# A change to a kernel

A Trainium2 kernel in raw Bass. Each change is traced through the code before it is run; then its result is given, and at the end why.

## The inputs

From the reference program:

~~~python
kernel_name = 'mk_xattn_ffn_d2_seqx_r8_c8e7ea'
~~~

The reference program's inputs, by name, type and shape:

~~~text
x: float32 [8, 128, 256]
ctx_2048: float32 [8, 128, 256]
L0_xattn_ssm_kernel: float32 [16, 256]
L0_xattn_D: float32 [16]
L0_ffn_Wr: float32 [256, 8]
L0_ffn_Wg: float32 [8, 256, 256]
L0_ffn_Wu: float32 [8, 256, 256]
L0_ffn_Wd: float32 [8, 256, 256]
L1_xattn_theta_w: float32 [64, 128]
L1_xattn_theta_b: float32 [64]
L1_xattn_phi_w: float32 [64, 128]
L1_xattn_phi_b: float32 [64]
L1_xattn_g_w: float32 [64, 128]
L1_xattn_g_b: float32 [64]
L1_xattn_ln_gamma: float32 [64, 256]
L1_xattn_ln_beta: float32 [64, 256]
L1_xattn_out_w: float32 [128, 64]
L1_xattn_out_b: float32 [128]
L1_ffn_gate_w: float32 [32, 256]
L1_ffn_w11: float32 [32, 128, 256]
L1_ffn_w33: float32 [32, 128, 256]
L1_ffn_w22: float32 [32, 256, 128]
L1_ffn_sw1: float32 [256, 256]
L1_ffn_sw2: float32 [256, 256]
L1_ffn_sw3: float32 [256, 256]
~~~

## The kernel

This version passes the check below. Parts that the changes do not touch are left out, as marked.

~~~python
from contextlib import ExitStack
import concourse.bass as bass
from concourse import mybir
P = 128
B, S, D = 8, 128, 256
TOK = B * S
KB = D // P
HALF = TOK // 2
HEADS, HD = 16, 8
PAIRS = HD * HD
KPAD = P - 1 + D + 1
UP_W = 2 * D
LAT = 64
E0, UNITS0 = 8, 16
E1, UNITS1 = 32, 34
GROUPS, GSIZE, TOPG, TOPK1 = 8, 4, 4, 6
ROUTE_SCALE = 2.5
SWIGLU_LIMIT = 7.0
EPS = 1e-5
TILES, TILE = (3, 2), (104, 112)
CHUNK = tuple(c * t for c, t in zip(TILES, TILE))
# ... lines 22 to 42 stand in the diff
    ACT = mybir.ActivationFunctionType
# ... lines 44 to 46 left out
        base = t[:]
        return bass.AP(base.tensor, base.offset + offset, [list(base.ap[0])] + [list(d) for d in dims])
    with ExitStack() as stack:
        def sb(name, shape, dt=f32):
            return stack.enter_context(nc.sbuf_tensor(name, shape, dt))
        def sem(name):
            return stack.enter_context(nc.semaphore(name))
        x_sb = sb("x_sb", [P, B, D])
        h_sb = sb("h_sb", [P, B, D])
        ctx_sb = sb("ctx_sb", [P, B, D])
        ident = sb("ident", [P, P])
# ... lines 58 to 70 left out
        up_raw = [sb(f"up_raw{i}", [P, UP_W]) for i in range(4)]
        down_raw = [sb(f"down_raw{i}", [P, D]) for i in range(4)]
        w_hi = [sb(f"w_hi{i}", [P, UP_W], f32r) for i in range(2)]
        w_lo = [sb(f"w_lo{i}", [P, UP_W], f32r) for i in range(2)]
        yT = sb("yT", [P, KB, TOK])
# ... lines 76 to 88 left out
        mask = sb("mask", [P, B, E1])
        rank = [sb(f"rank{i}", [P, B, 16 + E1]) for i in range(2)]
        nth = sb("nth", [P, B, E1])
        cum = [sb(f"cum{i}", [P, 4 + B, E1]) for i in range(2)]
        cend = [sb(f"cend{i}", [P, 16 + E1]) for i in range(2)]
        past = sb("past", [1, MAXC[1] + 2 - FIXED_CHUNKS[1], E1])
        before = sb("before", [P, P])
        ones = sb("ones", [P, P])
        slot_f = sb("slot_f", [P, B, E1])
        pick = [sb(f"pick{i}", [P, B, E1]) for i in range(2)]
        slot_k = sb("slot_k", [P, B])
        slot_i = sb("slot_i", [P, TOPK1, B], i32)
        chunk_no = sb("chunk_no", [1, MAXC[1] + 2])
        expert_f = sb("expert_f", [1, MAXC[1] + 2])
        extra_f = sb("extra_f", [1, MAXC[1] + 2])
        is_last = sb("is_last", [1, MAXC[1] + 2])
# ... lines 105 to 123 stand in the diff
        theta_b = sb("theta_b", [LAT, 1])
# ... lines 125 to 139 left out
        spread = sb("spread", [LAT, B])
        veps2 = sb("veps2", [LAT, B])
        rstd2 = sb("rstd2", [LAT, B])
        shift2 = sb("shift2", [LAT, B])
# ... lines 144 to 154 stand in the diff
        ctxr_sb = scoped("ctxr_sb", [P, KB, B, P])
# ... lines 156 to 166 left out
        up_copy = [scoped(f"up_copy{i}", [P, HALF]) for i in range(2)]
        silu_g = [scoped(f"silu_g{i}", [P, HALF]) for i in range(2)]
        hid = [scoped(f"hid{i}", [P, HALF]) for i in range(2)]
# ... lines 170 to 175 left out
        banks = stack.enter_context(nc.psum_tensor("banks", [P, 8 * 512], f32))
        bank = [banks[:, i * 512:(i + 1) * 512] for i in range(8)]
# ... lines 178 to 188 left out
        att_turned, q_copied = sem("att_turned"), sem("q_copied")
        kv_made, conv_done, prod_made, head_done = sem("kv_made"), sem("conv_done"), sem("prod_made"), sem("head_done")
        x_added = sem("x_added")
        hT_turned, hT_hi_made, hT_lo_made = sem("hT_turned"), sem("hT_hi_made"), sem("hT_lo_made")
        rw_hi_made, rw_split = sem("rw_hi_made"), sem("rw_split")
        lgT_done, lgT_copied, mask_made, ranked = sem("lgT_done"), sem("lgT_copied"), sem("mask_made"), sem("ranked")
        cum_made = sem("cum_made")
        nth_made, pool_step = sem("nth_made"), sem("pool_step")
        table_made, h_staged, slots_made = (sem(n) for n in ("table_made", "h_staged", "slots_made"))
        rows_sent = [sem(f"rows_sent{k}") for k in range(TOPK1)]
        s_u_copied = sem("s_u_copied")
        rows_init = sem("rows_init")
# ... lines 201 to 209 stand in the diff
                self.down_in = [sem(f"down_in{n}_{i}") for i in range(4)]
                self.rows_in = [sem(f"rows_in{n}_{i}") for i in range(4 // UPE[n])]
                self.sent = [sem(f"sent{n}_{i}") for i in range(4 // UPE[n])]
# ... lines 213 to 218 left out
        th_done, th_copied, ph_done, ph_copied, gx_done, gx_copied = (sem(n) for n in (
            "th_done", "th_copied", "ph_done", "ph_copied", "gx_done", "gx_copied"))
# ... lines 221 to 226 left out
        z_made, zg_made, zb_made, relu_made, w_done, ctx_added = (sem(n) for n in (
            "z_made", "zg_made", "zb_made", "relu_made", "w_done", "ctx_added"))
        out_done = sem("out_done")
        pre_in = sem("pre_in")
# ... lines 231 to 237 stand in the diff
        def chunk_of(n, i, r, ahead):
# ... lines 239 to 268 left out
        def wait_normed(eng, k, batches):
            eng.wait_ge(normed[1], 6 * k + min(batches, 4) + max(batches - 6, 0))
            if batches > 4:
# ... lines 272 to 286 stand in the diff
            if is_pre(n, c):
                return pre_in, 32 * PRES
# ... lines 289 to 296 left out
        PARTS = ((2, 4), (2, 2, 2, 2, 4, 4))
        def used(n, k):
            return sum(PARTS[0][:-1]) * n + sum(PARTS[n][:k])
# ... lines 300 to 306 stand in the diff
            sp.dma_start(skip_col[:], skip_d).then_inc(filt_in, 16)
            sp.dma_start(x_sb[:, 4:8], x_d[4:8].rearrange("b s d -> s b d")).then_inc(x_in[1], 16)
            sp.dma_start(ctxr_sb[:, 0], ctxr_d[0]).then_inc(ctxr_in, 16)
            sp.dma_start(ctxr_sb[:, 1], ctxr_d[1]).then_inc(ctxr_in, 16)
            sp.wait_ge(filt_summed, 1)
            sp.dma_start(filt_s, filt_row[:]).then_inc(filt_out, 16)
            sp.wait_ge(filt_out, 16)
            def load_toeplitz(h):
                src = bass.AP(filt_s.tensor, filt_s.offset + h * KPAD, [[1, P], [1, D]])
                sp.dma_start(toep[h % TOEPS][:], src).then_inc(toep_in[h % TOEPS], 16)
# ... lines 317 to 336 stand in the diff
                f, upe = ffns[n], UPE[n]
                if n == 1:
# ... lines 339 to 359 stand in the diff
                    if isinstance(i, int):
                        c = chunk_of(n, i, r, 0)[0]
                        return c, c + ahead, c + ahead
                    if last:
                        t = r // upe
# ... lines 365 to 376 stand in the diff
                    sp.dma_start(dst, src).then_inc(done, 16)
                for r in range(4):
                    load(up_raw[r][:], of_unit(up_d, r // upe, r % upe), f.up_in[r])
                for r in range(2 * n, 4):
                    load(down_raw[r][:], of_unit(down_d, r // upe, r % upe), f.down_in[r])
                for c in range(2 // upe):
# ... lines 383 to 389 stand in the diff
                def step(i, r, first, last):
# ... lines 391 to 443 left out
        def _(pool):
# ... lines 445 to 476 left out
            nc.gpsimd.affine_select(out=before[:], in_=ones[:], compare_op=ALU.is_gt, fill=0.0, base=0,
                                    pattern=[[1, P]], channel_multiplier=-1)
# ... lines 479 to 509 stand in the diff
                while far < ne:
                    pool.wait_ge(pool_step, pool_count[0])
                    nc.gpsimd.tensor_tensor(rank[1 - at][:, :, 16:16 + ne], rank[at][:, :, 16:16 + ne],
                                            rank[at][:, :, 16 - far:16 - far + ne], ALU.add).then_inc(pool_step, 1)
# ... lines 514 to 522 stand in the diff
                        if k == 0:
# ... lines 524 to 530 stand in the diff
                        return
# ... lines 532 to 538 left out
                    for t in range(TILES[n]):
                        nc.gpsimd.indirect_dma_start(
                            out=y_s[n], out_offset=bass.IndirectOffsetOnAxis(ap=place[slot][0:TILE[n], t:t + 1], axis=0),
                            in_=y_sb[slot][0:TILE[n], t, :], in_offset=None, bounds_check=TOPK[n] * TOK - 1,
                            oob_is_err=False).then_inc(f.sent[slot], 16)
                def step(i, r, first, last):
                    if not (first and r == 0):
                        send(i, r, -1)
# ... lines 547 to 552 stand in the diff
                    nc.gpsimd.tensor_tensor(x_sb[:], x_sb[:], ctx_sb[:], ALU.add).then_inc(ctx_added, 1)
# ... lines 554 to 575 left out
        def _(act):
# ... lines 577 to 589 left out
            def load_table(func, place):
                nc.scalar.activation(idle[:, place:place + 1], ident[0:1, 0:1], func)
# ... lines 592 to 597 left out
            for c in range(4):
                act.wait_ge(att_turned, c + 1)
                for blk in range(KB):
                    src = bank[c][:].rearrange("p (b k h i) -> p k b h i", b=2, k=KB, i=HD)[:, blk]
# ... lines 602 to 615 stand in the diff
                    act.wait_ge(hT_turned, 4 * n + c + 1)
                    half, k = c // 2, c % 2
# ... lines 618 to 626 left out
                else:
# ... lines 628 to 656 stand in the diff
                        act.wait_ge(f.xT_turned, c + 1)
                        par = cslot % 2
# ... lines 659 to 691 left out
                turns = run_steps(act, n, step)
# ... lines 693 to 698 stand in the diff
                    nc.scalar.activation(thT[0:LAT, 2 * c:2 * c + 2].rearrange("p b t -> p (b t)"), bank[c][0:LAT, :],
# ... lines 700 to 747 left out
        def _(dve):
            count = [0]
            def link(ins):
                count[0] += 1
                ins.then_inc(dve_step, 1)
                dve.wait_ge(dve_step, count[0])
# ... lines 754 to 789 left out
            def add_banks(turned, wait, first_bank, added=0):
                for c in range(4):
                    dve.wait_ge(turned, wait + c)
                    dst = x_sb[:, 2 * c:2 * c + 2].rearrange("p b d -> p (b d)")
                    ins = nc.vector.tensor_tensor(dst, dst, bank[first_bank + c][:], ALU.add)
                    ins.then_inc(x_added, 1)
                    if added:
                        statistics(c, added)
                        norm_step(1, c)
# ... lines 799 to 827 left out
            for h in range(HEADS):
# ... lines 829 to 837 stand in the diff
                    if far < 4:
                        link(ins)
                ins.then_inc(cum_made, 1)
            for n in range(2):
# ... lines 842 to 871 left out
                else:
# ... lines 873 to 913 left out
# ... lines 914 to 920 stand in the diff
                within = bank[7][:, 0:B * ne].rearrange("p (b e) -> p b e", e=ne)
# ... lines 922 to 930 left out
                link(nc.vector.scalar_tensor_tensor(out=jump[:, 0:ne], in0=before_e, scalar=float(CHUNK[n]),
                                                    in1=jump_row[n][:], op0=ALU.mult, op1=ALU.add))
# ... lines 933 to 939 stand in the diff
                    ahead, per_turn, added = 2 // UPE[n], PER_TURN[n], float(ADDED[n])
# ... lines 941 to 969 left out
                    link(nc.vector.scalar_tensor_tensor(out=experts_i[n][:, 0:count], in0=extra[:, ahead:],
                                                        scalar=float(ne), in1=expert[:, 0:count], op0=ALU.mult,
# ... lines 972 to 1005 stand in the diff
                        dve.wait_ge(f.x_hi_made, c + 1)
                        par = cslot % 2
# ... lines 1008 to 1017 left out
                    nc.vector.tensor_tensor(w_lo[slot % 2][:], up_home(n, c, slot), w_hi[slot % 2][:].bitcast(f32),
# ... lines 1019 to 1024 stand in the diff
# ... lines 1025 to 1044 left out
                for k in range(TOPK[n]):
                    parts = PARTS[n][k]
                    w = B // parts
                    for i in range(parts):
                        dve.wait_ge(y_in_done[k % 3][i], y_loaded(n, k, i))
# ... lines 1050 to 1055 stand in the diff
                        if n == 0 and k == last_k:
# ... lines 1057 to 1146 left out
        def _(pe):
# ... lines 1148 to 1177 left out
            def three_passes(out, w, xs, start, stop):
                (wh, wl), (xh, xl) = w, xs
                nc.tensor.matmul(out, wh, xh, start=start, stop=False)
                nc.tensor.matmul(out, wh, xl, start=False, stop=False)
                return nc.tensor.matmul(out, wl, xh, start=False, stop=stop)
            for n in range(2):
# ... lines 1184 to 1202 left out
                for b in range(B):
                    if b % 4 == 0:
                        pe.wait_ge(lgT_copied, 2 * n + b // 4 + 1)
                    last = nc.tensor.transpose(bank[6][:, b * 2 * ne:(b + 1) * 2 * ne],
# ... lines 1207 to 1257 stand in the diff
                        return
# ... lines 1259 to 1281 left out
                def down(i, r, ahead):
# ... lines 1283 to 1290 left out
                    for t in range(TILES[n]):
                        last = nc.tensor.matmul(y_home(n, cslot % 2, t),
                                                hid[slot % 2][:, t * TILE[n]:(t + 1) * TILE[n]], down_home(n, c, slot),
                                                start=first_unit and t % 2 == 0, stop=last_unit and t in (1, TILES[n] - 1),
                                                skip_group_check=True)
                    last.then_inc(f.down_done, 1)
# ... lines 1297 to 1302 stand in the diff
                    if first_unit and not (isinstance(c, int) and c < back):
                        pe.wait_ge(f.x_split, c - back + 1)
                    turn_rows(i, r, 2)
                def step(i, r, first, last):
                    if first:
                        if n == 0 and r == 2:
# ... lines 1309 to 1314 stand in the diff
                        ahead_of(r, lambda t: turn_later(i, t))
# ... lines 1316 to 1322 left out
                if n == 1:
                    continue
                pe.wait_ge(par_in, 160)
                pe.wait_ge(ctx_in, 16)
                pe.wait_ge(f.hid_made, 4 * turns)
                for c in range(4):
                    nc.tensor.matmul(bank[c][0:LAT, :], theta_sb[:],
                                     ctx_sb[:, 2 * c:2 * c + 2].rearrange("p b t -> p (b t)"), start=True, stop=True)\
                        .then_inc(th_done, 1)
# ... lines 1332 to 1418 left out
    def halves(w):
        return w.reshape(-1, D, KB, P).transpose(0, 2, 1, 3).reshape(-1, D, P)
# ... lines 1421 to 1444 left out
    ins = [nc.dram_tensor(f"in_{k}", a.shape, mybir.dt.from_np(a.dtype), kind="ExternalInput").ap()
           for k, a in arrays.items()]
# ... lines 1447 to 1453 left out
~~~

## The check

Each version is built for the chip and then run in the instruction-level simulator with its race detector on. The run must end, and the outputs must be finite and agree with the reference within bounds. A version can fail by a data race, a semaphore race, a deadlock, NaN or inf, wrong values, a read of memory that it has not written, or a refusal by the build. The simulator fills memory that was never written with NaN and refuses most reads of bytes that still belong to an earlier tile. The race detector takes semaphore waits and drains, with what follows from them, as order. Queue order serves between TensorE's matmuls and transposes, except in the row-tile case below; on another engine it does not order a compute instruction's write after an earlier compute instruction's read, whatever the distance. It also counts as data races, when nothing orders them, two engines on one PSUM bank and 32-partition quadrant, reads included; two matmuls from different row tiles of one tiling mode into one bank and quadrant; and two Pool instructions in which different Q7 cores both read or both write the same 16 partitions, the cores being counted from each operand's start partition. A wait on an engine's compute instruction covers its earlier compute instructions. Most reads of SBUF or PSUM bytes last written under another tensor's name are refused, padding included.

## Change 1, to the kernel above

~~~diff
--- before.py
+++ after.py
@@ -22,21 +22,37 @@
 TOPK = (2, TOPK1)
 EXPERTS = (E0, E1)
 UPE = (2, 1)
-MAXC = tuple(-(-(TOK * k // c + e) * u // 4) * 4 // u for k, e, u, c in zip(TOPK, EXPERTS, UPE, CHUNK))
+DENSE = (2, 4)
+SPARSE = tuple(e - d for e, d in zip(EXPERTS, DENSE))
+MAXC = tuple(-(-(TOK * k // c + e) * u // 4) * 4 // u for k, e, u, c in zip(TOPK, SPARSE, UPE, CHUNK))
 ROW0 = (0, MAXC[0] * CHUNK[0])
 PER_TURN = tuple(4 // u for u in UPE)
-ADDED = tuple(e - t for e, t in zip(EXPERTS, PER_TURN))
-PRE = ((0, 0), (11, 23))
+ADDED = tuple(e - t for e, t in zip(SPARSE, PER_TURN))
+PRE = ((0, 0), (11, 11 + 4))
 PRES = PRE[1][1] - PRE[1][0]
 FIXED_CHUNKS = tuple(a - t for a, t in zip(ADDED, PER_TURN))
 BUFS = 3
-EARLY, INIT1 = 24, 12
+EARLY, INIT1 = 24, 8
 TOEPS = 4
 ROW = D + 4
 NOWHERE = 1 << 24
+OUTSIDE = 1 << 22
 LOWEST = -3.0e38
 TAKEN = 9.0
 PAD = -5.0
+UNITS, HALVES, SUMS = [], [], []
+for n in range(2):
+    units, halves, sums = [], [], []
+    for e in ([] if n == 0 else [None]) + list(range(DENSE[n])):
+        parts = 2 if e is None or n == 0 else 1
+        for half in range(2):
+            halves += [(len(units) + p, half, len(sums), p == 0, p == parts - 1) for p in range(parts)]
+            sums.append((e, half))
+        units += [(e, p) for p in range(parts)]
+    UNITS.append(units)
+    HALVES.append(halves)
+    SUMS.append(sums)
+SHARED = 2
 def build(nc, x_d, ctx_d, ctxr_d, filt_d, skip_d, wr_d, up0_d, down0_d, theta_d, theta_b_d, phi_d, phi_b_d, g_d, g_b_d,
           gamma_d, beta_d, outw_d, outb_d, gate_d, up1_d, down1_d, out_d, filt_s, rows_s, y0_s, y1_s):
     f32, f32r, i32 = mybir.dt.float32, mybir.dt.float32r, mybir.dt.int32
@@ -105,19 +121,22 @@
         ends_f = sb("ends_f", [1, E1])
         last_f = sb("last_f", [1, 1])
         shift_f = sb("shift_f", [1, 1])
-        main_row = [sb(f"main_row{i}", [P, e]) for i, e in enumerate(EXPERTS)]
-        jump_row = [sb(f"jump_row{i}", [P, e]) for i, e in enumerate(EXPERTS)]
+        main_row = [sb(f"main_row{i}", [P, e]) for i, e in enumerate(SPARSE)]
+        jump_row = [sb(f"jump_row{i}", [P, e]) for i, e in enumerate(SPARSE)]
         jump = sb("jump", [P, E1])
-        ids = sb("ids", [P, TOPK1 - BUFS, B], i32)
+        ids = sb("ids", [P, TOPK1, B])
+        missing = sb("missing", [P, B])
         experts_i = [sb(f"experts_i{i}", [1, MAXC[1]], i32) for i in range(2)]
         more_f = sb("more_f", [1, 1])
         more_i = [sb(f"more_i{i}", [1, 1], i32) for i in range(2)]
         staged = sb("staged", [P, B, BUFS, ROW])
-        pre_own = sb("pre_own", [P, PRES - 4, 3 * D])
+        dense_hi = [sb(f"dense_hi{i}", [P, UP_W], f32r) for i in range(4)]
+        dense_lo = [sb(f"dense_lo{i}", [P, UP_W], f32r) for i in range(4)]
+        dense_down = [sb(f"dense_down{i}", [P, D]) for i in range(4)]
         empty = sb("empty", [P, ROW])
         yT_rows = yT[:].rearrange("p k t -> p (k t)").rearrange("p (b d) -> p b d", d=D)
         y_in = [h_sb[:], yT_rows] + [staged[:, :, k, 0:D] for k in range(BUFS)]\
-            + [pre_own[:].rearrange("p e w -> p (e w)")[:, 0:B * D].rearrange("p (b d) -> p b d", d=D)]
+            + [ctx_sb[:]]
         theta_sb = sb("theta_sb", [P, LAT])
         phi_sb = sb("phi_sb", [P, LAT])
         gw_sb = sb("gw_sb", [P, LAT])
@@ -144,11 +163,9 @@
         avg = sb("avg", [LAT, LAT])
         thT = sb("thT", [P, B, D])
         def pre_home(e):
-            own, e = PRES - 4, e - PRE[1][0]
-            if e < own:
-                return pre_own[:, e]
-            flat = (ctx_sb, thT)[(e - own) // 2][:].rearrange("p b d -> p (b d)")
-            return flat[:, (e - own) % 2 * 3 * D:((e - own) % 2 + 1) * 3 * D]
+            e = e - PRE[1][0]
+            flat = (ctx_sb, thT)[e // 2][:].rearrange("p b d -> p (b d)")
+            return flat[:, e % 2 * 3 * D:(e % 2 + 1) * 3 * D]
         scope = stack.enter_context(ExitStack())
         def scoped(name, shape, dt=f32):
             return scope.enter_context(nc.sbuf_tensor(name, shape, dt))
@@ -201,9 +218,10 @@
         logits_done, act_gate_in, act_gate_out = sem("logits_done"), sem("act_gate_in"), sem("act_gate_out")
         y_in_done = [[sem(f"y_in_done{k}_{i}") for i in range(4 if k else 2)] for k in range(3)]
         y_in_used = sem("y_in_used")
-        s_up_in, s_w_hi, s_w_split, s_g_done, s_u_done, s_silu, s_hid, s_down, yT_copied, y_turned = (sem(n) for n in (
-            "s_up_in", "s_w_hi", "s_w_split", "s_g_done", "s_u_done", "s_silu", "s_hid", "s_down", "yT_copied",
-            "y_turned"))
+        s_up_in, s_w_hi, s_w_split, s_g_done, s_u_done, s_silu, s_hid, s_down, dense_in, sum_added = (
+            sem(n) for n in (
+                "s_up_in", "s_w_hi", "s_w_split", "s_g_done", "s_u_done", "s_silu", "s_hid", "s_down", "dense_in",
+                "sum_added"))
         class Ffn:
             def __init__(self, n):
                 self.up_in = [sem(f"up_in{n}_{i}") for i in range(4)]
@@ -231,7 +249,7 @@
         block = stack.enter_context(nc.Block())
         up_d, down_d, y_s = [up0_d, up1_d], [down0_d, down1_d], [y0_s, y1_s]
         MAXT = [MAXC[n] * UPE[n] // 4 for n in range(2)]
-        MINT = [EXPERTS[n] * UPE[n] // 4 for n in range(2)]
+        MINT = [SPARSE[n] * UPE[n] // 4 for n in range(2)]
         FIXED = [MINT[n] - 2 for n in range(2)]
         def step_slot(i, r, ahead):
             return (r + ahead) % 4, i + (r + ahead) // 4
@@ -272,15 +290,30 @@
                 eng.wait_ge(normed[0], 2 * k + min(batches - 4, 2))
         def gate_up(n, r):
             if n == 0:
-                return bank[2 * r], bank[2 * r + 1]
-            return bank[r][:, 0:CHUNK[1]], bank[r][:, CHUNK[1]:2 * CHUNK[1]]
+                return bank[4 - 2 * r], bank[5 - 2 * r]
+            return bank[4 + r][:, 0:CHUNK[1]], bank[4 + r][:, CHUNK[1]:2 * CHUNK[1]]
         def turned(n, par):
             if n == 0:
-                return banks[:, 4 * 512:6 * 512].rearrange("p (k c) -> p k c", k=KB)[:, :, 0:CHUNK[0]]
-            return bank[2 + par][:, 0:KB * CHUNK[1]].rearrange("p (k c) -> p k c", k=KB)
+                return banks[:, 6 * 512:8 * 512].rearrange("p (k c) -> p k c", k=KB)[:, :, 0:CHUNK[0]]
+            return bank[6 + par][:, 0:KB * CHUNK[1]].rearrange("p (k c) -> p k c", k=KB)
         def y_home(n, par, t):
-            first = 6 * 512 if n == 0 else (4 + par) * 512
+            first = par * 512 * n
             return banks[0:TILE[n], first + t * D:first + (t + 1) * D]
+        def count_of(table, n):
+            return sum(len(t) for t in table[:n])
+        def raw_home(n, u):
+            if n == 1 and u >= SHARED:
+                return up_raw[2 + u % 2][:]
+            return up_raw[u][:]
+        def split_home(n, u):
+            if n == 1 and u < SHARED:
+                return w_hi[u][:], w_lo[u][:]
+            return dense_hi[u - SHARED * n][:], dense_lo[u - SHARED * n][:]
+        def sum_down(n, u):
+            return down_raw[u][:] if n == 1 and u < SHARED else dense_down[u - SHARED * n][:]
+        def sum_home(half, b):
+            first = half * 1024 + b * D
+            return banks[:, first:first + D]
         def is_pre(n, c):
             return isinstance(c, int) and PRE[n][0] <= c < PRE[n][1]
         def weights_in(f, n, kind, c, slot, filled):
@@ -300,7 +333,7 @@
         def y_loaded(n, k, i):
             return 16 * sum(1 for m in range(n + 1) for j in range(k % 3, (k if m == n else TOPK[m] - 1) + 1, 3)
                             if i < PARTS[m][j])
-        X_ATT0, X_FFN0, X_ATT1, X_END = 4, 8, 12, 20
+        X_ATT0, X_FFN0, X_ATT1, X_END = 4, 8, 12, 16
         @block.sync
         def _(sp):
             sp.dma_start(filt_row[:], filt_d).then_inc(filt_in, 16)
@@ -317,20 +350,36 @@
             for h in range(TOEPS):
                 load_toeplitz(h)
             sp.dma_start(ctx_sb[:], ctx_d.rearrange("b s d -> s b d")).then_inc(ctx_in, 16)
+            def load_dense(n, units):
+                for u in units:
+                    e, part = UNITS[n][u]
+                    second = n == 1 and u >= SHARED + 2
+                    sp.dma_start(raw_home(n, u), (up0_d, up1_d)[n][e * UPE[n] + part])                        .then_inc(s_up_in if second else dense_in, 16)
+            def load_dense_down(n):
+                for u, (e, part) in enumerate(UNITS[n]):
+                    if e is not None:
+                        sp.dma_start(sum_down(n, u), (down0_d, down1_d)[n][e * UPE[n] + part]).then_inc(dense_in, 16)
+            def zero_y(n):
+                for k in range(min(DENSE[n], TOPK[n])):
+                    sp.dma_start((y0_s, y1_s)[n][k * TOK:(k + 1) * TOK].rearrange("(b p) d -> p b d", p=P),
+                                 empty[:, 0:D].unsqueeze(1).to_broadcast([P, B, D])).then_inc(rows_init, 16)
+            load_dense(0, range(len(UNITS[0])))
+            load_dense_down(0)
             chunk_rows = [rows_s[ROW0[n]:ROW0[n] + MAXC[n] * CHUNK[n]] for n in range(2)]
             rows_v = [chunk_rows[n].rearrange("(c p) w -> p c w", p=TILE[n]) for n in range(2)]
             def empty_rows(n, chunk, count):
                 sp.dma_start(rows_v[n][:, chunk * TILES[n]:(chunk + count) * TILES[n]],
                              empty[0:TILE[n]].unsqueeze(1).to_broadcast([TILE[n], count * TILES[n], ROW]))\
                     .then_inc(rows_init, 16)
-            INIT = MAXC[0] // (HEADS // 2 - 1)
             sp.wait_ge(pool_made, EMPTY_MADE)
             for i in range(1, HEADS // 2):
                 for h in (2 * i + TOEPS - 2, 2 * i + TOEPS - 1):
                     if h < HEADS:
                         sp.wait_ge(conv_done, h - TOEPS + 1)
                         load_toeplitz(h)
-                empty_rows(0, (i - 1) * INIT, INIT)
+                if 2 * i <= MAXC[0]:
+                    empty_rows(0, 2 * i - 2, 2)
+            zero_y(0)
             for c in range(0, EARLY, INIT1):
                 empty_rows(1, c, INIT1)
             for n in range(2):
@@ -339,21 +388,27 @@
                     for u in range(2):
                         sp.dma_start(up_raw[u][:], up1_d[E1 + u]).then_inc(s_up_in, 16)
                         sp.dma_start(down_raw[u][:], down1_d[E1 + u]).then_inc(s_up_in, 16)
+                    sp.wait_ge(s_down, len(HALVES[0]))
+                    load_dense(1, range(SHARED, len(UNITS[1]))[0:2])
+                    load_dense_down(1)
+                    zero_y(1)
                     for c in range(EARLY, MAXC[1], INIT1):
                         empty_rows(1, c, INIT1)
+                    if DENSE[1]:
+                        sp.wait_ge(s_w_split, len(UNITS[0]) + SHARED + 2)
+                        load_dense(1, range(SHARED + 2, len(UNITS[1])))
                     for e in range(*PRE[1]):
                         if e == PRE[1][1] - 4:
                             sp.wait_ge(ctx_added, 1)
                             sp.wait_ge(th_done, 4)
                         if e == PRE[1][1] - 2:
                             sp.wait_ge(sc_done, B)
-                        sp.dma_start(pre_home(e)[:, 0:UP_W], up1_d[e]).then_inc(pre_in, 16)
-                        sp.dma_start(pre_home(e)[:, UP_W:UP_W + D], down1_d[e]).then_inc(pre_in, 16)
+                        sp.dma_start(pre_home(e)[:, 0:UP_W], up1_d[DENSE[1] + e]).then_inc(pre_in, 16)
+                        sp.dma_start(pre_home(e)[:, UP_W:UP_W + D], down1_d[DENSE[1] + e]).then_inc(pre_in, 16)
                 def wait_sent(c):
                     k = min(c, TOPK[n] - 1)
                     sp.wait_ge(rows_sent[k], 16 * B * (2 if n == 1 and k < TOPK[0] else 1))
-                if n == 1:
-                    sp.wait_ge(s_w_split, 2)
+                sp.wait_ge(s_w_split, count_of(UNITS, n + 1))
                 rows = chunk_rows[n].rearrange("(c t p) w -> c p t w", t=TILES[n], p=TILE[n])
                 def units(i, r, last):
                     ahead = 2 // upe
@@ -365,12 +420,13 @@
                         return ADDED[n] + t, ADDED[n] + t + ahead, MAXC[n] - PER_TURN[n] + t + ahead
                     c = chunk_of(n, i, r, 0)[0]
                     code = sp.value_load(experts_i[n][0:1, bass.ds(c - FIXED_CHUNKS[n], 1)], min_val=0,
-                                         max_val=MAXC[n] * EXPERTS[n] ** 2 - 1)
-                    return code % EXPERTS[n], (code // EXPERTS[n]) % EXPERTS[n], code // EXPERTS[n] ** 2
+                                         max_val=MAXC[n] * SPARSE[n] ** 2 - 1)
+                    return code % SPARSE[n], (code // SPARSE[n]) % SPARSE[n], code // SPARSE[n] ** 2
                 def of_unit(w, e, part):
+                    first = DENSE[n] * upe + part
                     if isinstance(e, int):
-                        return w[n][e * upe + part]
-                    return w[n][bass.ds(e * upe + part, 1)].squeeze(0)
+                        return w[n][e * upe + first]
+                    return w[n][bass.ds(e * upe + first, 1)].squeeze(0)
                 def rows_of(c):
                     return rows[c] if isinstance(c, int) else rows[bass.ds(c, 1)].squeeze(0)
                 def load(dst, src, done):
@@ -383,7 +439,7 @@
                     wait_sent(c)
                     load(rowbuf[c][0:TILE[n], 0:TILES[n]], rows_of(c), f.rows_in[c])
                 if n == 1:
-                    sp.wait_ge(s_down, 4)
+                    sp.wait_ge(s_down, len(HALVES[0]) + 2 * SHARED)
                     for r in range(2):
                         load(down_raw[r][:], of_unit(down_d, r, 0), f.down_in[r])
                 held = [None]
@@ -479,31 +535,34 @@
             nc.gpsimd.iota(chunk_no[:], pattern=[[1, MAXC[1] + 2]], base=0, channel_multiplier=0,
                            allow_small_or_imprecise_dtypes=True)
             for n in range(2):
-                c, first, last, add = CHUNK[n], ADDED[n], MAXC[n] - PER_TURN[n], EXPERTS[n] - PER_TURN[n]
+                c, first, last, add = CHUNK[n], ADDED[n], MAXC[n] - PER_TURN[n], SPARSE[n] - PER_TURN[n]
                 for table, step, base, base_last in ((main_row[n], c, 0, last * c),
                                                      (jump_row[n], -c, (first - 1) * c, (first - 1 - last) * c)):
                     nc.gpsimd.iota(table[:, 0:add], pattern=[[step, add]], base=base, channel_multiplier=0,
                                    allow_small_or_imprecise_dtypes=True)
-                    nc.gpsimd.iota(table[:, add:EXPERTS[n]], pattern=[[step, PER_TURN[n]]], base=base_last,
+                    nc.gpsimd.iota(table[:, add:SPARSE[n]], pattern=[[step, PER_TURN[n]]], base=base_last,
                                    channel_multiplier=0, allow_small_or_imprecise_dtypes=True)
-            nc.gpsimd.iota(ids[:], pattern=[[TOK, TOPK1 - BUFS], [P, B]], base=BUFS * TOK, channel_multiplier=1)
-            nc.gpsimd.iota(staged[:, :, :, D + 1].bitcast(i32), pattern=[[P, B], [TOK, BUFS]], base=0,
-                           channel_multiplier=1)
+            nc.gpsimd.iota(ids[:], pattern=[[TOK, TOPK1], [P, B]], base=0, channel_multiplier=1,
+                           allow_small_or_imprecise_dtypes=True)
             nc.gpsimd.memset(staged[:, :, :, D + 2:ROW], 0.0)
             nc.gpsimd.memset(avg[:], 1.0 / LAT).then_inc(pool_made, 1)
+            def split_units(n):
+                first = count_of(UNITS, n)
+                for u in range(len(UNITS[n])):
+                    high, low = split_home(n, u)
+                    pool.wait_ge(s_w_hi, first + u + 1)
+                    nc.gpsimd.tensor_tensor(low, raw_home(n, u), high.bitcast(f32), ALU.subtract)\
+                        .then_inc(s_w_split, 1)
             pool_count = [0]
             pool.wait_ge(dve_consts, 1)
             for n in range(2):
                 f = ffns[n]
-                if n == 1:
-                    for u in range(2):
-                        pool.wait_ge(s_w_hi, u + 1)
-                        nc.gpsimd.tensor_tensor(w_lo[u][:], up_raw[u][:], w_hi[u][:].bitcast(f32), ALU.subtract)\
-                            .then_inc(s_w_split, 1)
                 power(1 if n == 0 else 3)
-                ne = EXPERTS[n]
+                if n == 0:
+                    split_units(0)
+                ne = SPARSE[n]
                 pool.wait_ge(mask_made, n + 1)
-                src, far = mask[:, :, 0:ne], 1
+                src, far = mask[:, :, DENSE[n]:EXPERTS[n]], 1
                 nc.gpsimd.tensor_copy(rank[0][:, :, 16:16 + ne], src).then_inc(pool_step, 1)
                 pool_count[0] += 1
                 at = 0
@@ -514,9 +573,11 @@
                     pool_count[0] += 1
                     at, far = 1 - at, 2 * far
                 pool.wait_ge(pool_step, pool_count[0])
-                nc.gpsimd.tensor_tensor(nth[:, :, 0:ne], rank[at][:, :, 16:16 + ne], src, ALU.mult)\
-                    .then_inc(nth_made, 1)
-                pool.wait_ge(rows_init, 16 * (HEADS // 2 - 1 + (EARLY, MAXC[1])[n] // INIT1))
+                nc.gpsimd.tensor_tensor(nth[:, :, 0:ne], rank[at][:, :, 16:16 + ne], src, ALU.mult)
+                nc.gpsimd.tensor_scalar(missing[:], rank[at][:, :, 16 + ne - 1], -float(TOK), float(TOPK[n] * TOK),
+                                        ALU.mult, ALU.add).then_inc(nth_made, 1)
+                zeroed = sum(min(d, k) for d, k in zip(DENSE[:n + 1], TOPK))
+                pool.wait_ge(rows_init, 16 * (MAXC[0] // 2 + (EARLY, MAXC[1])[n] // INIT1 + zeroed))
                 for k in range(TOPK[n]):
                     pool.wait_ge(slots_made, n * TOPK[0] + k + 1)
                     for b in range(B):
@@ -524,7 +585,8 @@
                             pool.wait_ge(h_staged, n * B + b + 1)
                         nc.gpsimd.indirect_dma_start(
                             out=rows_s, out_offset=bass.IndirectOffsetOnAxis(ap=slot_i[:, k, b:b + 1], axis=0),
-                            in_=staged[:, b, k % BUFS, :], in_offset=None).then_inc(rows_sent[k], 16)
+                            in_=staged[:, b, k % BUFS, :], in_offset=None,
+                            bounds_check=ROW0[1] + MAXC[1] * CHUNK[1] - 1, oob_is_err=False).then_inc(rows_sent[k], 16)
                 def send(i, r, ahead):
                     c, _, last_unit, slot, _ = chunk_of(n, i, r, ahead)
                     if not last_unit:
@@ -547,6 +609,7 @@
                 turns = run_steps(pool, n, step)
                 send(turns, 0, -1)
                 if n == 0:
+                    split_units(1)
                     power(2)
                     wait_normed(pool, 2, B)
                     pool.wait_ge(ctx_in, 16)
@@ -602,14 +665,22 @@
                     dst = qT[:, :, blk].rearrange("p h (b i) -> p b h i", i=HD)[:, 2 * c:2 * c + 2]
                     last = nc.scalar.activation(dst, src, ACT.Copy)
                 last.then_inc(q_copied, 1)
+            def high_units(n):
+                if n == 1:
+                    act.wait_ge(s_up_in, 64)
+                for u in range(len(UNITS[n])):
+                    if u == SHARED * n:
+                        act.wait_ge(dense_in, 16 * (2 * len(UNITS[0]) + (DENSE[1] + min(DENSE[1], 2)) * n))
+                    if n == 1 and u == SHARED + 2:
+                        act.wait_ge(s_up_in, 32 * SHARED + 16 * (DENSE[1] - 2))
+                    nc.scalar.activation(split_home(n, u)[0], raw_home(n, u), ACT.Copy).then_inc(s_w_hi, 1)
             for n in range(2):
                 f, ne = ffns[n], EXPERTS[n]
                 ahead_of = prepared(n)
+                if n == 0:
+                    act.wait_ge(att_turned, 8)
+                    high_units(0)
                 load_table((ACT.Exp, ACT.Sigmoid)[n], 2 * n)
-                if n == 1:
-                    act.wait_ge(s_up_in, 64)
-                    for u in range(2):
-                        nc.scalar.activation(w_hi[u][:], up_raw[u][:], ACT.Copy).then_inc(s_w_hi, 1)
                 for c in range(4):
                     if c % 2 == 0:
                         normalise_group(1 if n == 0 else 3, c // 2)
@@ -628,29 +699,25 @@
                     act.wait_ge(act_gate_in, 2)
                     nc.scalar.activation(score[:, :, 0:E1], score[:, :, 0:E1], ACT.Sigmoid).then_inc(act_gate_out, 1)
                 def shared_silu(q):
-                    act.wait_ge(s_g_done, q + 1)
+                    done = count_of(HALVES, n) + q
+                    act.wait_ge(s_g_done, done + 1)
                     if q >= 2:
-                        act.wait_ge(s_hid, q - 1)
+                        act.wait_ge(s_hid, done - 1)
                     nc.scalar.activation(silu_g[q % 2][:], bank[4][:], ACT.Silu).then_inc(s_silu, 1)
-                    act.wait_ge(s_u_done, q + 1)
+                    act.wait_ge(s_u_done, done + 1)
                     nc.scalar.activation(up_copy[q % 2][:], bank[5][:], ACT.Copy).then_inc(s_u_copied, 1)
+                if n == 0:
+                    load_table(ACT.Silu, 1)
+                spread = (4, 2)[n]
                 for b in range(B):
-                    if n == 1 and b % 2 == 0 and b < 4:
-                        shared_silu(b // 2)
+                    if b % spread == 0 and b // spread < min(2, len(HALVES[n])):
+                        shared_silu(b // spread)
                     copies = min(TOPK[n], BUFS)
                     nc.scalar.activation(staged[:, b, 0:copies, 0:D],
                                          h_sb[:, b].unsqueeze(1).to_broadcast([P, copies, D]), ACT.Copy)\
                         .then_inc(h_staged, 1)
-                if n == 0:
-                    load_table(ACT.Silu, 1)
-                if n == 1:
-                    shared_silu(2)
-                    shared_silu(3)
-                    for c in range(4):
-                        act.wait_ge(s_down, 4)
-                        half, k = c % 2, c // 2
-                        nc.scalar.activation(yT[:, k, half * HALF:(half + 1) * HALF], bank[c][:], ACT.Copy)\
-                            .then_inc(yT_copied, 1)
+                for q in range(2, len(HALVES[n])):
+                    shared_silu(q)
                 def high_parts(i, r, ahead):
                     c, first_unit, _, cslot, _ = chunk_of(n, i, r, ahead)
                     if first_unit:
@@ -693,6 +760,7 @@
                 take_y(turns, 0, -1)
                 if n == 1:
                     continue
+                high_units(1)
                 act.wait_ge(par_in, 160)
                 for c in range(4):
                     act.wait_ge(th_done, c + 1)
@@ -829,9 +897,9 @@
                 head(h)
             add_banks(att_turned, 4 + 1, 0, X_ATT0)
             def sum_over_blocks(n):
-                ne = EXPERTS[n]
+                ne = SPARSE[n]
                 dve.wait_ge(mask_made, n + 1)
-                link(nc.vector.tensor_copy(cum[0][:, 4:4 + B, 0:ne], mask[:, :, 0:ne]))
+                link(nc.vector.tensor_copy(cum[0][:, 4:4 + B, 0:ne], mask[:, :, DENSE[n]:EXPERTS[n]]))
                 for at, far in ((0, 1), (1, 2), (0, 4)):
                     ins = nc.vector.tensor_tensor(cum[1 - at][:, 4:4 + B, 0:ne], cum[at][:, 4:4 + B, 0:ne],
                                                   cum[at][:, 4 - far:4 - far + B, 0:ne], ALU.add)
@@ -914,7 +982,7 @@
                     link(nc.vector.scalar_tensor_tensor(out=g[:], in0=g[:], scalar=ROUTE_SCALE,
                                                         in1=grec[:].unsqueeze(2).to_broadcast([P, B, E1]),
                                                         op0=ALU.mult, op1=ALU.mult))
-                ne = EXPERTS[n]
+                ne = SPARSE[n]
                 dve.wait_ge(mask_made, n + 1)
                 dve.wait_ge(ranked, n + 1)
                 dve.wait_ge(pool_made, POOL_CONSTS)
@@ -933,7 +1001,8 @@
                 link(nc.vector.scalar_tensor_tensor(out=sf, in0=within, scalar=float(CHUNK[n]),
                                                     in1=jump[:, 0:ne].unsqueeze(1).to_broadcast([P, B, ne]),
                                                     op0=ALU.is_ge, op1=ALU.mult))
-                link(nc.vector.tensor_tensor(sf, sf, within, ALU.add))
+                link(nc.vector.scalar_tensor_tensor(out=sf, in0=sf, scalar=-float(OUTSIDE), in1=within, op0=ALU.add,
+                                                    op1=ALU.add))
                 link(nc.vector.tensor_tensor(sf, sf, main_row[n][:].unsqueeze(1).to_broadcast([P, B, ne]), ALU.add))
                 dve.wait_ge(nth_made, n + 1)
                 def chunk_table():
@@ -972,34 +1041,66 @@
                                                         op1=ALU.add))
                     nc.vector.tensor_copy(more_i[n][:], more_f[:]).then_inc(table_made, 1)
                 def shared_hid(q):
-                    dve.wait_ge(s_u_copied, q + 1)
+                    done = count_of(HALVES, n) + q
+                    dve.wait_ge(s_u_copied, done + 1)
                     if q >= 2:
-                        dve.wait_ge(s_down, q - 1)
-                    nc.vector.tensor_tensor(hid[q % 2][:], silu_g[q % 2][:], up_copy[q % 2][:], ALU.mult)\
-                        .then_inc(s_hid, 1)
+                        dve.wait_ge(s_down, done - 1)
+                    if n == 0:
+                        ins = nc.vector.scalar_tensor_tensor(out=hid[q % 2][:], in0=silu_g[q % 2][:], scalar=SWIGLU_LIMIT,
+                                                             in1=up_copy[q % 2][:], op0=ALU.min, op1=ALU.mult)
+                    else:
+                        ins = nc.vector.tensor_tensor(hid[q % 2][:], silu_g[q % 2][:], up_copy[q % 2][:], ALU.mult)
+                    ins.then_inc(s_hid, 1)
+                def add_sum(q):
+                    _, half, i, _, last_part = HALVES[n][q]
+                    if not last_part:
+                        return
+                    expert, done = SUMS[n][i][0], count_of(SUMS, n) + i
+                    dve.wait_ge(s_down, count_of(HALVES, n) + q + 1)
+                    if i >= 2:
+                        dve.wait_ge(sum_added, done - 1)
+                    if expert is None:
+                        for b in range(0, 4, 2):
+                            dst = x_sb[:, 4 * half + b:4 * half + b + 2].rearrange("p b d -> p (b d)")
+                            last = nc.vector.tensor_tensor(dst, dst, bank[2 * half + b // 2][:], ALU.add)
+                    else:
+                        for b in range(4):
+                            dst = x_sb[:, 4 * half + b]
+                            last = nc.vector.scalar_tensor_tensor(
+                                out=dst, in0=sum_home(half, b), scalar=g[:, 4 * half + b, expert:expert + 1], in1=dst,
+                                op0=ALU.mult, op1=ALU.add)
+                    last.then_inc(sum_added, 1)
+                def halves(first, end):
+                    for q in range(first, min(end, len(HALVES[n]))):
+                        shared_hid(q)
+                        if q >= 2:
+                            add_sum(q - 2)
+                gs = g[:, :, DENSE[n]:EXPERTS[n]]
+                copies = min(TOPK[n], BUFS)
+                link(nc.vector.tensor_tensor(staged[:, :, 0:copies, D + 1].bitcast(i32),
+                                             ids[:, 0:copies].rearrange("p k b -> p b k"),
+                                             missing[:].unsqueeze(2).to_broadcast([P, B, copies]), ALU.add))
+                after = ((0, 2), (0, 2, 3, 6, 8, 10))[n]
                 for k in range(TOPK[n]):
+                    if k:
+                        halves(after[k - 1], after[k])
                     if k == 1:
-                        if n == 1:
-                            shared_hid(0)
-                            shared_hid(1)
                         chunk_table()
-                    if k in (3, 4):
-                        shared_hid(k - 1)
                     if k >= BUFS:
                         dve.wait_ge(rows_sent[k - BUFS], 16 * B * (2 if k - BUFS < TOPK[0] else 1))
-                        link(nc.vector.tensor_copy(staged[:, :, k - BUFS, D + 1].bitcast(i32), ids[:, k - BUFS]))
-                    for values, buf in ((sf, pick[0]), (g[:], pick[1])):
+                        link(nc.vector.tensor_tensor(staged[:, :, k - BUFS, D + 1].bitcast(i32), ids[:, k], missing[:],
+                                                     ALU.add))
+                    for values, buf in ((sf, pick[0]), (gs, pick[1])):
                         pk = buf[:, :, 0:ne]
                         link(nc.vector.scalar_tensor_tensor(out=pk, in0=nth[:, :, 0:ne], scalar=float(k + 1),
                                                             in1=values, op0=ALU.is_equal, op1=ALU.mult))
                         if values is sf:
                             link(nc.vector.tensor_reduce(slot_k[:], pk, AX.X, ALU.add))
-                            link(nc.vector.tensor_scalar(slot_i[:, k, :], slot_k[:], float(ROW0[n]), None,
+                            link(nc.vector.tensor_scalar(slot_i[:, k, :], slot_k[:], float(ROW0[n] + OUTSIDE), None,
                                                          ALU.add))
                         else:
                             nc.vector.tensor_reduce(staged[:, :, k % BUFS, D], pk, AX.X, ALU.add).then_inc(slots_made, 1)
-                if n == 1:
-                    add_banks(y_turned, 1, 4)
+                halves(after[-1], len(HALVES[n]))
                 def low_parts(i, r, ahead):
                     c, first_unit, _, cslot, _ = chunk_of(n, i, r, ahead)
                     if first_unit:
@@ -1019,6 +1120,8 @@
                                             ALU.subtract).then_inc(f.w_split, 1)
                 low_parts(0, 0, 0)
                 low_parts(0, 1, 0)
+                for q in range(max(len(HALVES[n]) - 2, 0), len(HALVES[n])):
+                    add_sum(q)
                 def step(i, r, first, last):
                     s = 4 * i + r
                     _, _, last_unit, cslot, filled = chunk_of(n, i, r, 0)
@@ -1050,6 +1153,8 @@
                         if k:
                             of_before = PARTS[n][k - 1]
                             dve.wait_ge(y_in_used, used(n, k - 1) + i * of_before // parts + 1)
+                        elif i == 0 and SUMS[n]:
+                            dve.wait_ge(sum_added, count_of(SUMS, n + 1))
                         part = x_sb[:, w * i:w * i + w]
                         nc.vector.tensor_tensor(part, part, y_in[k][:, w * i:w * i + w], ALU.add)\
                             .then_inc(x_added if k == last_k else y_in_used, 1)
@@ -1207,51 +1312,44 @@
                                                up_copy[b // 4][0:2 * ne, (b % 4) * P:(b % 4 + 1) * P], ident[0:2 * ne, 0:2 * ne])
                 last.then_inc(logits_done, 1)
                 def shared_up(q):
-                    u, half = q // 2, q % 2
-                    pe.wait_ge(s_w_split, u + 1)
+                    unit, half, _, _, _ = HALVES[n][q]
+                    done = count_of(HALVES, n) + q
+                    pe.wait_ge(s_w_split, count_of(UNITS, n) + unit + 1)
+                    high, low = split_home(n, unit)
                     cols = slice(half * HALF, (half + 1) * HALF)
-                    for m, done in enumerate((s_g_done, s_u_done)):
+                    for m, signal in enumerate((s_g_done, s_u_done)):
                         if q:
-                            pe.wait_ge((s_silu, s_u_copied)[m], q)
+                            pe.wait_ge((s_silu, s_u_copied)[m], done)
                         for k in range(KB):
                             wc = slice((m * KB + k) * P, (m * KB + k + 1) * P)
-                            last = three_passes(bank[4 + m][:], (w_hi[u][:, wc], w_lo[u][:, wc]),
+                            last = three_passes(bank[4 + m][:], (high[:, wc], low[:, wc]),
                                                 (hT_hi[:, k, cols], hT_lo[:, k, cols]), k == 0, k == KB - 1)
-                        last.then_inc(done, 1)
+                        last.then_inc(signal, 1)
                 def shared_down(q):
-                    u, half = q // 2, q % 2
-                    pe.wait_ge(s_hid, q + 1)
-                    for k in range(KB):
-                        last = nc.tensor.matmul(bank[2 * k + half][:], down_raw[u][:, k * P:(k + 1) * P],
-                                                hid[q % 2][:], start=(u == 0), stop=(u == 1))
+                    unit, half, i, first_part, last_part = HALVES[n][q]
+                    pe.wait_ge(s_hid, count_of(HALVES, n) + q + 1)
+                    if i >= 2 and first_part:
+                        pe.wait_ge(sum_added, count_of(SUMS, n) + i - 1)
+                    for b in range(4):
+                        last = nc.tensor.matmul(sum_home(half, b), hid[q % 2][:, b * P:(b + 1) * P], sum_down(n, unit),
+                                                start=first_part and b % 2 == 0, stop=last_part and b % 2 == 1,
+                                                skip_group_check=True)
                     last.then_inc(s_down, 1)
-                if n == 1:
-                    pe.wait_ge(lgT_copied, 4)
+                pe.wait_ge(lgT_copied, 2 * n + 2)
+                if HALVES[n]:
                     shared_up(0)
-                    shared_up(1)
                 pe.wait_ge(mask_made, n + 1)
                 pe.wait_ge(pool_made, POOL_CONSTS)
-                mk = mask[:, :, 0:ne]
+                ne = SPARSE[n]
+                mk = mask[:, :, DENSE[n]:EXPERTS[n]]
                 nc.tensor.matmul(bank[7][:, 0:B * ne], before[:], mk, start=True, stop=False, skip_group_check=True)
                 pe.wait_ge(cum_made, n + 1)
                 nc.tensor.matmul(bank[7][:, 0:(B + 1) * ne], ones[:], cum[1][:, 3:4 + B, 0:ne], start=False,
                                  stop=True, skip_group_check=True).then_inc(ranked, 1)
-                if n == 1:
-                    shared_down(0)
-                    shared_up(2)
-                    shared_down(1)
-                    shared_up(3)
-                    shared_down(2)
-                    shared_down(3)
-                    pe.wait_ge(yT_copied, 4)
-                    for b in range(B):
-                        for k in range(KB):
-                            col = (b % 2) * D + k * P
-                            last = nc.tensor.transpose(bank[4 + b // 2][:, col:col + P],
-                                                       yT[:, k, b * P:(b + 1) * P], ident[:])
-                        if b % 2:
-                            last.then_inc(y_turned, 1)
-                    pe.wait_ge(x_added, X_ATT1 + 4)
+                for q in range(1, len(HALVES[n])):
+                    shared_up(q)
+                    if q < len(HALVES[n]) - 1:
+                        shared_down(q - 1)
                 def turn_rows(i, r, ahead):
                     c, first_unit, _, slot, filled = chunk_of(n, i, r, ahead)
                     if not first_unit:
@@ -1297,6 +1395,10 @@
                 turn_rows(0, 0, 0)
                 if upe == 1:
                     turn_rows(0, 1, 0)
+                for q in range(max(len(HALVES[n]) - 2, 0), len(HALVES[n])):
+                    shared_down(q)
+                pe.wait_ge(s_silu, count_of(HALVES, n + 1))
+                pe.wait_ge(s_u_copied, count_of(HALVES, n + 1))
                 def turn_later(i, r):
                     c, first_unit, _, _, _ = chunk_of(n, i, r, 2)
                     back = (1, 2)[n]
@@ -1309,6 +1411,8 @@
                             down(i, r, -1)
                             up(i, r, first)
                         else:
+                            if r == 1 and SUMS[n]:
+                                pe.wait_ge(sum_added, count_of(SUMS, n + 1))
                             up(i, r, first)
                             if r:
                                 down(i, r, -1)
~~~

### Trace

1. Hunks in order.
 - Constants: DENSE, SPARSE, MAXC, PRE, INIT1, OUTSIDE; tables UNITS/HALVES/SUMS.
 - Buffers: `ids` becomes fp32; `missing`, `dense_hi/lo/down` are new; `pre_own` goes; `y_in[5]` is `ctx_sb`.
 - Semaphores: `dense_in` and `sum_added` replace `yT_copied` and `y_turned`.
 - PSUM: `gate_up`, `turned`, `y_home` move banks; `sum_home` is new. X_END 20→16.
 - SP: dense loads, `zero_y`, new waits, `of_unit` offset.
 - Pool: `split_units`, `missing`, bounded scatter.
 - Act: `high_units`, `shared_silu` in both layers.
 - DVE: `add_sum`, `halves`, slot arithmetic.
 - PE: `shared_up/down` in both layers, tail waits, a `sum_added` wait at r == 1.

2. Constants. CHUNK = (312, 224), SPARSE = (6, 28). MAXC[0]: 6+6 = 12 chunks; MAXC[1]: 27+28 = 55, rounded to 56. ADDED = (4, 24), FIXED_CHUNKS = (2, 20), PRES = 4. UNITS lengths are 4 and 6, HALVES 8 and 12, SUMS 4 and 10.

3. Does `rows_init` add up? Layer 0: `empty_rows(0, 2*i-2, 2)` runs for i = 1..6, `zero_y(0)` gives 2, the early loop 24/8 = 3: 11. Pool waits 16*(6+3+2) = 176, which agrees. Layer 1 adds 4 + 4, so 19 against 6+7+6 = 19. All waits are full totals; the layer 1 DMAs are issued only after layer 0 scatters were awaited.

4. Do `dense_in` and `s_up_in` add up? Layer 0: four up and four down loads, 128; Act waits 16*2*4 = 128. Layer 1: units 2 and 3 plus four downs give 224; Act waits 16*(8+4+2) = 224. Units 4 and 5 raise `s_up_in` to 96, which is 64+32. SP loads them after `s_w_split` >= 8, meaning Pool split units 2 and 3 out of `up_raw[2]`, `up_raw[3]`. Pool needs only `s_w_hi` 8, and Act stalls at unit 4 after giving that, so no cycle. The lines ordering the layer 1 load of `up_raw[2]` after layer 0's last expert read are left out at the end of SP's loop.

5. Are dropped choices handled? `sf` carries -2^22, exact in fp32; a token with no (k+1)-th sparse expert sums to 0, so `slot_i` = ROW0 + 4194304, above the bound 12*312 + 56*224 - 1 = 16287, and `oob_is_err=False` drops it. `missing` = (TOPK - count)*TOK shifts ids upward, leaving the lowest rows, at most min(DENSE, TOPK) of them, which `zero_y` filled. `missing` follows the `pool_step` wait and carries `nth_made`, which DVE awaits. Values close.

6. Is the accumulation sound in `shared_down`? `sum_home` puts b = 0, 1 in one bank. `start=first_part and b % 2 == 0` clears that bank's bits, so b = 1 overwrites and the second part adds, as the Trainium skill's PSUM page gives for one `first_mm` per bank. lhsT is [128, 128], rhs [128, 256], output 256 columns.

7. Deadlock in layer 0's eight halves? DVE: k = 0, hid 0 and 1, chunk table, k = 1, hid 2..7. PE: up(1), down(0) at `s_hid` 1, up(2), down(1), ... down(4) needs `sum_added` 1, given by `add_sum(1)` after hid(3). hid(7) needs `s_down` 6, and down(5) precedes up(7). Tail: PE turns rows, down(6) needs `sum_added` 2 (from `add_sum(3)`, after hid(5)), then down(7); DVE does `low_parts`, then `add_sum(6)`, `add_sum(7)`. It ends at 4, which PE's r == 1 wait names. Layer 1 has the same shape; its total is 14.

8. Bank 7: `turned` now takes banks 6 and 7, where DVE reads `within`. In layer 0 PE has passed `s_hid` 6 before `turn_rows(0, 0, 0)`, and hid(2) follows `chunk_table()` on DVE, so those reads are finished. Layer 1 passes `s_hid` 8+10 likewise. Banks 4 and 5 go to the experts after `pe.wait_ge(s_silu, ...)` and `s_u_copied`. Banks 0 to 3 go to them after the `sum_added` wait at r == 1.

9. What follows the layer 0 expert loop in these banks? `y_home(0, par, t)` now starts at `par * 512 * n` = 0: tiles 0, 1, 2 occupy columns 0..767, banks 0 and 1, partitions 0 to 103. Formerly these were banks 6 and 7. After the loop PE runs `pe.wait_ge(par_in, 160)`, `pe.wait_ge(ctx_in, 16)`, `pe.wait_ge(f.hid_made, 4 * turns)`, then `nc.tensor.matmul(bank[c][0:LAT, :], theta_sb[:], ...)` for c = 0..3, with `start=True`. This writes banks 0 and 1 in quadrants 0 and 1.

10. Which reader still owns banks 0 and 1? The last chunk's result is taken by `take_y(turns, 0, -1)` on Act, after PE's last down projection. `hid_made` at 4*turns says the last hidden tile was written by DVE; it comes before the last down projection, hence before the copy of y. It was the right guard when banks 0 to 3 were gate/up banks. `ctx_in` is one early load, and `par_in` counts parameter loads. None of these three is shown to depend on Act's last copy. Act's own `act.wait_ge(th_done, c + 1)` points the other way.

11. Could an unseen wait close it? Seven lines, 1316 to 1322, sit between the step and `if n == 1: continue`. They are unchanged, and under the old map no y bank was touched by these matmuls. A wait there on the last y copy cannot be excluded, but no printed line shows one. A wait inside `down` for reuse of a y slot precedes a write of the next chunk, and after the last chunk there is no next. Queue order covers only PE's own writes. The Trainium skill's PSUM page says a TensorE write against a ScalarE read of one bank and quadrant is a collision even at other columns.

12. Remaining places. Space: `pre_own` frees 8*768*4 = 24576 bytes, the dense tiles add 20480. X_END = 16 fits, because the old `add_banks(y_turned...)` increments are gone. `ctx_sb` as `y_in[5]` is loaded for k = 5 of layer 1, when its two preloaded experts should have been used. `of_unit` and the preloads both add DENSE. SWIGLU handling of the routed path is left out.

13. Weighing: counts, values and the shared pipeline close. The open fault is the theta matmul into banks 0 and 1 while Act reads the last layer 0 y there. It follows the last down projection at once, so an overlap is likely in timing and unordered in any case. The forecast is a data race on PSUM, unless a left-out line holds PE for that copy.

Verdict before the run: it fails with a data race (chance of passing: 30 in 100).

### Result

The version failed with a data race.

~~~text
PsumBankConflict: PSUM bank conflict (core 0): Activation READ(banks) and the earlier PE WRITE(banks) both use PSUM bank 0, partitions 0-31, and nothing orders them: the earlier instruction is PE instruction #459 and engine Activation is only synchronized with PE instructions through #458.
Prior Instruction I-4372 :  PE Matmult wait:S[hid_made0]>=R[PE_tmp_4362] out=[dt.float32@banks_set:[[4096, 64], [1, 512]]] in=[dt.float32@ctx_sb_set:[[2048, 128], [1, 512]], dt.float32@theta_sb_set:[[64, 128], [1, 64]]] start_tensor_calc=True stop_tensor_calc=True tile_size=(128, 64) tile_position=(0, 0)  update:S[th_done]++1
Current Instruction I-1744 : ACT Activation wait:S[down_done0]>=R[Activation_tmp_1741] out=[dt.float32@y_sb1_set:[[768, 104], [1, 256]]] in=[dt.float32@banks_set:[[4096, 104], [1, 256]], 0, dt.float32@meta1_set:[[6, 104], [1, 1]], 0] func=ActivationFunctionType.Copy 
~~~

## Trying a fix

Steps 9 and 10 found it: the earlier write is PE #459, the theta matmul that updates `th_done` after waiting only for `hid_made0`. The current Activation read, behind `down_done0`, copies layer 0's last y from bank 0, where `y_home` now starts. PE needs a wait covering that copy. Act's next printed signal is `s_w_hi` from `high_units(1)`.

~~~diff
--- before.py
+++ after.py
@@ -1428,4 +1428,5 @@
                     continue
                 pe.wait_ge(par_in, 160)
+                pe.wait_ge(s_w_hi, len(UNITS[0]) + 1)
                 pe.wait_ge(ctx_in, 16)
                 pe.wait_ge(f.hid_made, 4 * turns)
~~~

Act calls `take_y(turns, 0, -1)` before `high_units(1)`, so `s_w_hi` at 5 covers the last y copy before theta writes bank 0. Its first unit needs only `s_up_in` 64, whose loads SP issues before its `th_done` wait, so no cycle appears. Later increments come from Act in order. The main risk is layer 1, which the first message may hide: the ten sums, new waits and reused homes have not yet been shown to run cleanly. Chance of passing: 66 in 100.

The patched version passed the check.

The pass shows the copy now ordered before theta, and that layer 1 ran cleanly behind it; the patched version was not run on a chip. One phrase of the try is false: "waiting only for `hid_made0`", since `par_in` and `ctx_in` are awaited too. The cure orders more than needed: theta also waits for the four shared-weight loads behind `s_up_in` 64 and the first high-part copy.

## Why change 1 failed

The rule that decides: two engines on one PSUM bank and 32-partition quadrant need an order, reads included; the check states it. Before the change y lay in banks 6 and 7, apart from the theta outputs in banks 0 to 3. A chip can be harmed too (not run): the matmul can overwrite y before it is read, and the Trainium skill's PSUM page says such a collision raises an error and returns wrong data.

The trace in hindsight. The forecast was right; steps 9 and 10 decided it and hold. Recounted: 12 and 56 chunks, waits of 176 and 224, bound 16287, halves 8 and 12, sums 4 and 10, 24576 bytes freed against 20480 added. Step 11's open doubt, a closing wait in the left-out lines, is settled by the message's "nothing orders them". Step 11's remark on slot reuse inside `down`, step 10's placing of the hidden-tile write on DVE and step 4's reuse of `up_raw[2]` rested on left-out lines. The failing run left the end of layer 0, layer 1 and the final values unsettled; the patched version's pass settles these for the simulator.

To carry over. When a change moves results to other PSUM banks, list every later access to the new banks by another engine, those after the loop included, and check that it is ordered after the new tenant's last access, since a wait chosen for the old tenant may fire earlier.
